# A change to a kernel

A Trainium2 kernel in raw Bass. Each change is traced through the code before it is run; then its result is given, and at the end why.

## The inputs

From the reference program:

~~~python
kernel_name = 'mk_decoder_preln_d1_seqx_r2_1687d3'
~~~

The reference program's inputs, by name, type and shape:

~~~text
x: float32 [16, 100, 512]
ctx_768: float32 [16, 722, 384]
L0_attn_Wq: float32 [512, 512]
L0_attn_bq: float32 [512]
L0_attn_Wk: float32 [512, 512]
L0_attn_bk: float32 [512]
L0_attn_Wv: float32 [512, 512]
L0_attn_bv: float32 [512]
L0_attn_Wo: float32 [512, 512]
L0_attn_bo: float32 [512]
L0_xattn_q_w: float32 [512, 512]
L0_xattn_q_b: float32 [512]
L0_xattn_kv_w: float32 [384, 1024]
L0_xattn_kv_b: float32 [1024]
L0_xattn_proj_w: float32 [512, 512]
L0_xattn_proj_b: float32 [512]
L0_ffn_gate_w: float32 [8, 512]
L0_ffn_gate_b: float32 [8]
L0_ffn_expert_w: float32 [8, 512, 512]
L0_ffn_expert_b: float32 [8, 512]
~~~

## The kernel

This version passes the check below. Parts that the changes do not touch are left out, as marked.

~~~python
from contextlib import ExitStack
import concourse.bass as bass
import numpy as np
from concourse import mybir
F32 = mybir.dt.float32
F16 = mybir.dt.float16
ALU = mybir.AluOpType
ACT = mybir.ActivationFunctionType
AXIS = mybir.AxisListType
P = 128
B, L, D = 16, 100, 512
LC, DC = 722, 384
H, DH = 16, 32
E = 8
T = B * L
KD, KC = D // P, DC // P
HT = P // DH
CT = 6
CW = 128
CLAST = LC - (CT - 1) * CW
LCP = CT * CW
HC = LC // 2
HP = LCP // 2
HV = 2 * DH + 1
VP = HV + 1
PT = 3 * HT * L
GROUPS = H // HT
MSCALE = 2.0 ** -15
WSCALE = 32.0
# ... lines 30 to 33 left out
BANK = 512
KLOW, KHIGH, QLOW, QHIGH = range(4)
PHASES = 5
STEPS = [
# ... lines 38 to 51 left out
    ["T2a", "exp2a", "SO", "CK4"],
    ["T2b", "exp2b", "CK5", "high2a", "low2a", "max_A3", "CK6"],
    ["A3", "OP", "high2b"],
    ["B3", "stats_mid", "max_B3", "CV4", "norm_mid", "CV5", "bias_mid"],
    ["MX3", "X2T", "low2b", "PV1"],
    ["T3a", "exp3a", "stats_x", "CQ", "norm_x", "high3a"],
    ["T3b", "exp3b", "CK7", "split_cq", "PV2", "high3b"],
]
TAIL = ("low3a", "low3b", "PV3", "scale_heads", "TT", "TP")
# ... lines 61 to 67 stand in the diff
EARLY_ROWS = B * L - 2 * L
LATE = 2
TILES = EARLY + LATE
SLOT_TILES = (2 * EARLY_ROWS + E * (P - 1)) // P
SLOTS = SLOT_TILES * P
# ... lines 73 to 76 left out
def turn(t):
    return (sum(tile_rows(t)) - 1) // L + 2
def moved(steps, name, to):
    return [[c for c in step if c != name] + ([name] if h == to else []) for h, step in enumerate(steps)]
# ... lines 81 to 109 stand in the diff
    ([f"ST{j + 2}"] if j + 2 < SLOT_TILES else []) + [f"SM{j}"] + END_EXTRA.get(j + 1, []) for j in range(SLOT_TILES)]
def steps_of(n):
    if n == B - 1:
        return LAST_STEPS
    if n == B:
        return END_STEPS
    every = [list(step) for step in (moved(STEPS, "TP", 7) if n == B - 2 else STEPS)]
    for t in range(EARLY - 1):
        if turn(t) == n:
            for h, name in ((2, "FS"), (3, "FN"), (5, "FX"), (7, "FL")):
                every[h].append(f"{name}{t}")
    extra = GATE_EXTRA if n == B - 2 else {2: ["FG0"], 7: ["BV0", "BV1"]} if n < 0 else {}
    for h, names in extra.items():
        every[h] += names
    return every
# ... lines 125 to 131 stand in the diff
        self.cross, self.prep, self.tail = 0 <= n < B, n < B - 1, n >= 1
        self.steps = [[c for c in step if c[:2] in FFN_KINDS or self._has(c)] for step in steps_of(n)]
        self.order = [c for step in self.steps for c in step if is_chunk(c)]
        self.first = before.first + len(before.order) if before else 0
        self.first_split = before.first_split + sum(c in SPLIT for c in before.order) if before else 0
    def _has(self, name):
        return self.tail if name in TAIL else self.cross if name in CROSS else self.prep
    def bank(self, chunk):
        return (self.done(chunk) - 1) % 4
    def bank_free(self, chunk):
        return self.done(chunk) - 4 if self.done(chunk) > 4 else None
    def done(self, chunk):
        return self.first + self.order.index(chunk) + 1
# ... lines 145 to 153 left out
def build_layer(nc, x, ctx, sWq, sbq, sWk, sbk, sWv, sbv, sWo, sbo, cWq, cbq, cWkv, cbkv, cWp, cbp,
                gW, gb, eW, eb, rope, x2_dram, out):
    with ExitStack() as stack:
        def sb(name, shape, dt=F32):
            return stack.enter_context(nc.sbuf_tensor(name, shape, dt))
        def sem(name):
            return stack.enter_context(nc.semaphore(name))
        bank = sb("bank", [P, 4 * KD * 2 * D + KC * 4 * D + KD * 2 * D + 2 * 2 * KD * LCP + 2 * (4 * PT + P - L)], F16)
# ... lines 162 to 171 left out
        wT_all = bank[:, 0:E * KD * 2 * D].rearrange("p (e k s f) -> p e k s f", e=E, k=KD, s=2)
# ... lines 173 to 221 left out
        psum = stack.enter_context(nc.psum_tensor("psum", [P, 8, BANK], F32))
        score = psum[:, 0:HT]
        filler = [psum[:, b] for b in (6, 7, 4, 5)]
# ... lines 225 to 231 left out
        chunk_ready, chunk_high, chunk_out = sem("chunk_ready"), sem("chunk_high"), sem("chunk_out")
# ... lines 233 to 247 left out
        def split3(pe, out_ap, pairs):
            last = None
            for i, (a, b) in enumerate(pairs):
                for j, (pa, pb) in enumerate(((0, 0), (0, 1), (1, 0))):
                    last = pe.matmul(out_ap, a(pa), b(pb), start=(i == 0 and j == 0),
                                     stop=(i == len(pairs) - 1 and j == 2))
            return last
# ... lines 255 to 262 left out
        xT3 = [early_T if t < EARLY else late_T[t - EARLY] for t in range(TILES)]
# ... lines 264 to 277 left out
        part = ring32["first"], ring32["second"]
        row_sum = ([y_kept[:, i] for i in range(4)] + [cv_all[1].bitcast(F32)[:, i * D:(i + 1) * D] for i in range(6)] +
                   [prob16[1].bitcast(F32)[:, 0:D]])
        STACK = 72
# ... lines 282 to 286 left out
        e_bias_raw = x_norm[1][0:STACK]
# ... lines 288 to 293 left out
        g_raw, g_T, g_bias = sv_space.bitcast(F32)[0:E], sb("g_T", [P, 2, KD, E], F16), sb("g_bias", [P, E])
        gates, picked, first, tie, g_scaled = (
            route_all[:, i * TILES * E:(i + 1) * TILES * E].rearrange("p (t e) -> p t e", e=E) for i in range(5))
        rank = sb("rank", [P, E])
        best = sb("best", [P, TILES])
# ... lines 299 to 305 left out
        slot_f = sb("slot_f", [P, 2, EARLY])
# ... lines 307 to 309 left out
        expert_i = sb("expert_i", [1, SLOT_TILES], mybir.dt.int32)
        after_probs = prob[:].rearrange("p i n -> p (i n)")
        gT_tok = after_probs[0:STACK, 0:TILES * P // 2].bitcast(F16).rearrange("e (t p) -> e t p", t=TILES)
        g_loaded, e_bias_loaded, gates_zeroed = sem("g_loaded"), sem("e_bias_loaded"), sem("gates_zeroed")
        y_loaded = [sem(f"y_loaded{t}") for t in range(TILES)]
        y_stored = sem("y_stored")
        again_loaded = [sem(f"again_loaded{i}") for i in range(4)]
        e_loaded = [sem(f"e_loaded{e}") for e in range(E)]
# ... lines 318 to 325 stand in the diff
        place_consts, picks_ready, first_ready, placed = (
            sem(n) for n in ("place_consts", "picks_ready", "first_ready", "placed"))
        place_step, experts_ready = sem("place_step"), sem("experts_ready")
        ring_zeroed, slots_zeroed = sem("ring_zeroed"), sem("slots_zeroed")
# ... lines 330 to 332 left out
        slot_ready, slot_out = sem("slot_ready"), sem("slot_out")
# ... lines 334 to 337 left out
        y_ready, g_part_set = sem("y_ready"), sem("g_part_set")
        its = {it.n: it for it in iterations()}
# ... lines 340 to 346 left out
        def load_y(sp, t):
# ... lines 348 to 351 left out
            if 2 <= t < EARLY:
                sp.wait_ge(y_stored, 16 * (t - 1))
                sp.wait_ge(chunk_out, its[turn(t - 2)].done(f"FX{t - 2}"))
# ... lines 355 to 357 left out
            sp.wait_ge(f_norm, t + 1)
            sp.dma_start(xn_dram[at:at + n], y_norm[t][0:n]).then_inc(y_stored, 16)
        def load_again(sp, t):
            at, n = tile_rows(t)
# ... lines 362 to 367 stand in the diff
            sp.wait_ge(sum_done, t + 1)
            sp.dma_start(out.rearrange("b l d -> (b l) d")[at:at + n], row_sum[t][0:n])\
              .then_inc(sum_stored[t % 4], 16)
        def load_sum(sp, t):
            sp.dma_start(row_sum[t][0:tile_rows(t)[1]], x2_rows(t)).then_inc(sum_loaded[t], 16)
        def store_late(sp, t):
            at, n = tile_rows(t)
            sp.dma_start(out.rearrange("b l d -> (b l) d")[at:at + n], y[t]).then_inc(late_stored, 16)
        def load_slots(sp, j):
            sp.dma_start(slots[:, j % 4], xs_dram[j * P:(j + 1) * P]).then_inc(slots_loaded[j % 4], 16)
        def store_slots(sp, j):
            sp.wait_ge(slot_out, j + 1)
            sp.dma_start(ys_dram[j * P:(j + 1) * P], slots_out[:, j % 4]).then_inc(slots_stored[j % 4], 16)
        def all_scattered(engine):
            for i in range(4):
                engine.wait_ge(scattered[i], 32 * ((EARLY - i + 3) // 4))
# ... lines 384 to 407 stand in the diff
            else:
                pe.wait_ge(slot_out, j - 3)
            if j == 0:
                pe.wait_ge(experts_ready, 1)
            pe.wait_ge(chunk_out, its[B].done(f"ST{j}"))
            e = pe.value_load(expert_i[0:1, j:j + 1], min_val=0, max_val=E - 1)
            split3(pe, psum[:, j % 4, 0:D], [(lambda p, k=k: slotsT[j % 3][:, p, k],
                                              lambda p, k=k: wT_all[:, bass.ds(e, 1), k, p].rearrange("p e f -> p (e f)"))
                                             for k in range(KD)]).then_inc(slot_ready, 1)
        def act_slots(act, j):
            act.wait_ge(slot_ready, j + 1)
            if j >= 4:
# ... lines 420 to 457 stand in the diff
                dve.wait_ge(g_exp, part + 1)
                step(dve.tensor_reduce(most, g, AXIS.X, ALU.add))
                step(dve.reciprocal(most, most))
                step(dve.tensor_tensor(g, g, over(best), ALU.mult))
            elif stage == 2:
                dve.wait_ge(rank_set, E)
                take_most(g)
                step(dve.tensor_tensor(pick, high, over(best), ALU.is_equal))
                step(dve.scalar_tensor_tensor(low, pick, -4.0, g, ALU.mult, ALU.add))
            else:
                take_most(low)
# ... lines 469 to 475 stand in the diff
            dve.memset(e_bias_raw, 0.0).then_inc(stack_zeroed, 1)
        def dve_stack(dve, part):
            tiles = routed_tiles(part)
# ... lines 479 to 486 stand in the diff
                dve.tensor_copy(gates_stack[:, tiles, DH * i:DH * i + E], gates_high[:, tiles]).then_inc(stacked, 1)
            dve.tensor_tensor(gates_stack[:, tiles, 2 * DH:2 * DH + E], gates[:, tiles], gates_high[:, tiles],
                              ALU.subtract).then_inc(stacked, 1)
        def dve_bias_split(dve):
            dve.wait_ge(e_bias_loaded, 48)
            dve.tensor_copy(e_bias, e_bias_raw).then_inc(eb_high, 1)
            dve.wait_ge(eb_high, 1)
            low = slice(DH, DH + E)
            dve.tensor_tensor(e_bias[low], e_bias_raw[low], e_bias[low], ALU.subtract).then_inc(eb_split, 1)
        def dve_picks(dve):
            tiles = routed_tiles(0)
            dve.tensor_tensor(first_of[:], picked[:, tiles], first[:, tiles], ALU.subtract).then_inc(first_ready, 1)
            dve.wait_ge(place_consts, PLACE_CONSTS)
            rows = tile_rows(EARLY - 1)[1]
            dve.tensor_copy(picked16[:, 0:EARLY - 1], picked[:, 0:EARLY - 1]).then_inc(picks_ready, 1)
            dve.tensor_copy(picked16[0:rows, EARLY - 1], picked[0:rows, EARLY - 1]).then_inc(picks_ready, 1)
        def dve_place(dve, ranks):
            done = [0] if ranks is not None else [10]
            def step(op):
                op.then_inc(place_step, 1)
                done[0] += 1
                dve.wait_ge(place_step, done[0])
# ... lines 509 to 524 left out
            dve.tensor_copy(slot_i[:], slot_f[:]).then_inc(placed, 1)
            assert done[0] == 10
        def place_experts(dve, step):
# ... lines 528 to 531 left out
            for i, pick in enumerate((first_of[:], first[:, routed_tiles(0)])):
                step(dve.tensor_tensor(g_pick[:, i], pick, g_scaled[:, routed_tiles(0)], ALU.mult))
                dve.tensor_reduce(g_part[:, i], g_pick[:, i], AXIS.X, ALU.add).then_inc(g_part_set, 1)
        def ffn_vector(dve):
            def add_parts(t):
                dve.wait_ge(parts_loaded[t], 32)
                s = row_sum[t]
                dve.scalar_tensor_tensor(s, part[0][:, t % 4], g_part[:, 0, t:t + 1], s, ALU.mult, ALU.add)\
                   .then_inc(sum_step, 1)
                dve.wait_ge(sum_step, t + 1)
                dve.scalar_tensor_tensor(s, part[1][:, t % 4], g_part[:, 1, t:t + 1], s, ALU.mult, ALU.add)\
# ... lines 543 to 559 stand in the diff
                pool.wait_ge(placed, 1)
            pool.wait_ge(again_loaded[t % 4], 16 * (t // 4 + 1))
            for i in range(2):
                pool.indirect_dma_start(xs_dram[:, :], bass.IndirectOffsetOnAxis(ap=slot_i[0:n, i, t:t + 1], axis=0),
                                        y_again[t][0:n], None).then_inc(scattered[t % 4], 16)
        def ffn_pool(pool):
            for i in range(4):
                pool.wait_ge(slots_stored[i], 16 * ((SLOT_TILES - i + 3) // 4))
# ... lines 568 to 576 left out
        def ffn_norm(pool, t):
            n = y[t].shape[0]
            if t == EARLY:
                pool.wait_ge(chunk_out, its[B - 1].all_before())
            pool.wait_ge(f_stats, t + 1)
            pool.tensor_scalar(nmean3[0:n, t:t + 1], moments3[0:n, t, 0:1], -1.0, None, ALU.mult).then_inc(f_half, 1)
            pool.tensor_scalar(rstd3[0:n, t:t + 1], moments3[0:n, t, 1:2], EPS, None, ALU.add).then_inc(f_half, 1)
# ... lines 584 to 599 left out
        def sync_iteration(sp, it):
            n = it.n
            if n == 1:
                sp.wait_ge(ring_zeroed, 1)
                sp.dma_start(xs_dram.rearrange("(j p) d -> p j d", p=P),
                             y_kept[:, 0].unsqueeze(1).to_broadcast([P, SLOT_TILES, D])).then_inc(slots_zeroed, 16)
# ... lines 606 to 618 left out
            if it.tail:
                sp.wait_ge(chunk_out, it.done("TP"))
# ... lines 621 to 628 left out
            if n == B - 2:
# ... lines 630 to 632 left out
                sp.wait_ge(chunk_out, it.done(f"FL{EARLY - 1}"))
# ... lines 634 to 639 left out
        def last_loads(sp, it):
            sp.wait_ge(chunk_out, it.all_before())
            sp.wait_ge(exp_done, 2 * GROUPS * (B - 1))
            for e in range(3, E - 1):
# ... lines 644 to 653 stand in the diff
            for j in range(4):
                load_slots(sp, j)
            for j in range(SLOT_TILES):
                if j + 4 < SLOT_TILES:
                    sp.wait_ge(chunk_out, it.done(f"ST{j}"))
                    load_slots(sp, j + 4)
                if j >= 2:
                    store_slots(sp, j - 2)
                if 4 <= j < 4 + EARLY:
                    if j == 4:
                        sp.wait_ge(chunk_out, it.done("PV3"))
# ... lines 665 to 672 stand in the diff
            load_x(sp, 0)
            sp.dma_start(raw[:, 0], sWq.rearrange("(k p) f -> p k f", p=P)).then_inc(raw_loaded[0], 16)
            sp.dma_start(rope_t[:], rope).then_inc(const_loaded, 16)
            for i, b in enumerate((sbq, sbk, cbq, cbkv[0:D], sbv, cbkv[D:2 * D])):
# ... lines 677 to 679 left out
            sp.dma_start(g_bias[:], gb.partition_broadcast(P)).then_inc(const_loaded, 16)
# ... lines 681 to 691 left out
        def pe_chunk(pe, it, name):
# ... lines 693 to 697 left out
            last = None
            kind, i = name[:2], int(name[2:]) if name[2:].isdigit() else 0
            if name in ("X1T", "X2T"):
                pe.wait_ge(norm_done, 2 * m + (1 if name == "X1T" else 2))
                for k in range(KD):
                    last = pe.transpose(f[:, k * L:(k + 1) * L], x_norm[name == "X2T"][0:L, k * P:(k + 1) * P],
                                        ident[0:L, 0:L])
            elif kind == "BV":
# ... lines 706 to 708 left out
                last = split3(pe, f[0:L, 0:D],
                              [(lambda p, k=k: b_value[:, i, p, k:k + 1].to_broadcast([P, L]),
                                lambda p, k=k: w[:, k, p]) for k in range(KD)])
            elif name in ("SQ", "SK", "CQ"):
# ... lines 713 to 716 left out
                for o in range(KD):
                    last = split3(pe, f[:, o * L:(o + 1) * L],
                                  [(lambda p, k=k: w[:, k, p, o * P:(o + 1) * P], lambda p, k=k: xT[:, p, k])
                                   for k in range(KD)])
            elif name == "SV":
                last = split3(pe, f[0:L, 0:D], [(lambda p, k=k: xT[:, p, k], lambda p, k=k: w_self["v"][:, k, p])
                                                for k in range(KD)])
            elif kind == "SS":
# ... lines 725 to 730 left out
                for o in range(KD):
                    for c, (a, b) in enumerate(((QHIGH, KHIGH), (QHIGH, KLOW), (QLOW, KHIGH))):
                        for g, bank in ((i, f), (i + 1, filler[it.bank(other)])):
                            rows = slice(DH * g, DH * (g + 1))
                            last = pe.matmul(bank[0:L, o * L:(o + 1) * L], split_qk[rows, a, o], split_qk[rows, b, o],
                                             start=c == 0, stop=c == 2)
                            if o == KD - 1 and c == 2:
                                last.then_inc(chunk_ready, 1)
                return
            elif kind == "SP":
                pe.wait_ge(s_scaled, 4 * m + i + 1)
                for j in range(4):
                    last = pe.transpose(f[0:L, j * L:(j + 1) * L], s_sc[:, i, j * L:(j + 1) * L], ident[0:L, 0:L])
            elif name == "SO":
                pe.wait_ge(chunk_out, it.done("SP3"))
                for o in range(KD):
                    for j, (pv, pp) in enumerate(((0, 0), (0, 1), (1, 0))):
                        for c in range(HT):
                            last = pe.matmul(f[DH * c:DH * (c + 1), o * L:(o + 1) * L], sv[:, HT * o + c, pv],
                                             s_scT[:, c, (pp * KD + o) * L:(pp * KD + o + 1) * L],
                                             start=j == 0, stop=j == 2)
            elif kind == "MX":
                pe.wait_ge(max_joined, GROUPS * it.n + i + 1)
                last = pe.transpose(f[:, 0:L], c_max[:], ident[0:L, 0:L])
            elif kind == "PV":
                n, odd = (it.n - 1, not it.odd) if i == GROUPS - 1 else (it.n, it.odd)
                pe.wait_ge(prob_low, 2 * (GROUPS * n + i) + 2)
                for c in range(HT):
                    for t in range(CT):
                        r = CLAST if t == CT - 1 else CW
                        for p in range(2):
                            at = ((p * 2 + t // 3) * HT + c) * 3 * L + t % 3 * L
                            last = pe.matmul(f[:, c * HV:(c + 1) * HV], prob16[i % 2][0:r, at:at + P],
                                             cv[odd][0:r, t, HT * i + c, 0:HV],
                                             start=t + p == 0, stop=t + p == CT)
            elif name == "TT":
                pe.wait_ge(c_out_done, it.n)
                for k in range(KD):
                    last = pe.transpose(f[:, k * L:(k + 1) * L], c_out[:, k * P:(k + 1) * P], ident[0:L, 0:L])
            elif name in ("OP", "TP"):
                pe.wait_ge(chunk_out, it.done("SO" if name == "OP" else "TT"))
                w = w_self["o"] if name == "OP" else w_cross["p"]
                rows = oT if name == "OP" else tT
                last = split3(pe, f[0:L, 0:D], [(lambda p, k=k: rows[:, p, k], lambda p, k=k: w[:, k, p])
                                                for k in range(KD)])
            elif kind == "CX":
                pe.wait_ge(ctx_loaded, 16 * 2 * (m + 1))
                k, hf = i // 2, i % 2
                for j in range(3):
                    r = CLAST if 3 * hf + j == CT - 1 else CW
                    last = pe.transpose(f[:, j * CW:j * CW + r], c_raw[0:r, 3 * hf + j, k * P:(k + 1) * P],
                                        ident[0:r, 0:r])
            elif kind == "CK":
# ... lines 784 to 787 left out
                last = split3(pe, f[:, 0:HC],
                              [(lambda p, k=k: w_kv[:, k, p, o * P:(o + 1) * P],
                                lambda p, k=k: cT[:, k, p, hf * HC:(hf + 1) * HC]) for k in range(KC)])
            elif kind == "FG":
                pe.wait_ge(g_loaded, 16)
                for k in range(KD):
                    last = pe.transpose(f[:, k * E:(k + 1) * E], g_raw[:, k * P:(k + 1) * P], ident[0:E, 0:E])
            elif kind == "FW":
                e, k = int(name[2]), int(name[3])
                pe.wait_ge(e_loaded[e], 16)
                for o in range(KD):
                    last = pe.transpose(f[:, o * P:(o + 1) * P], raw_e[e][:, o, k * P:(k + 1) * P], ident[:])
            elif kind == "FX":
                pe.wait_ge(f_norm, i + 1)
                n = y[i].shape[0]
                for k in range(KD):
                    last = pe.transpose(f[:, k * n:(k + 1) * n], y_norm[i][:, k * P:(k + 1) * P], ident[0:n, 0:n])
            elif kind == "ST":
                pe.wait_ge(slots_loaded[i % 4], 16 * (i // 4 + 1))
                for k in range(KD):
# ... lines 808 to 824 stand in the diff
                          start=True, stop=False)
                for t in range(EARLY):
                    last = pe.matmul(f[:, (t + 1) * E:(EARLY + 1) * E].rearrange("p (t e) -> p t e", e=E), ones16[:],
                                     picked16[:, t].unsqueeze(1).to_broadcast([P, EARLY - t, E]),
                                     start=False, stop=t == EARLY - 1)
            elif kind == "FL":
                pe.wait_ge(chunk_out, it.done(f"FX{i}"))
                last = split3(pe, f[0:y[i].shape[0], 0:E],
                              [(lambda p, k=k: xT3[i][:, p, k], lambda p, k=k: g_T[:, p, k]) for k in range(KD)])
            elif kind == "CV":
# ... lines 835 to 838 left out
                last = split3(pe, f[0:r, 0:D],
                              [(lambda p, k=k: cT[:, k, p, i * CW:i * CW + r],
                                lambda p, k=k: w_kv[:, k, p, D:2 * D]) for k in range(KC)])
            last.then_inc(chunk_ready, 1)
        def pe_scores(pe, it, o, hf):
# ... lines 844 to 848 left out
            if hf == 0:
                pe.wait_ge(chunk_out, its[it.n - 1].done(f"CK{2 * o + 1}"))
# ... lines 851 to 856 left out
            for i, (a, b) in enumerate(((0, 0), (0, 1), (1, 0))):
                for c in range(HT):
                    rows = slice(DH * c, DH * (c + 1))
                    last = pe.matmul(score[0:L, c, 0:HC], cq[it.odd][rows, a, o],
                                     split_k[it.odd][rows, b, o, hf * HC:(hf + 1) * HC], start=i == 0, stop=i == 2)
            last.then_inc(score_ready, 1)
        def pe_turned_scores(pe, it, o, part):
            if part == 0:
                pe.wait_ge(chunk_out, it.done(f"MX{o}"))
            else:
                pe.wait_ge(exp_done, 2 * (GROUPS * it.n + o) + 1)
            for j in range(3):
                t = 3 * part + j
                for i, (a, b) in enumerate(((0, 0), (0, 1), (1, 0), (None, None))):
                    for c in range(HT):
                        rows = slice(DH * c, DH * (c + 1))
                        last = pe.matmul(score[:, c, j * L:(j + 1) * L],
# ... lines 874 to 876 left out
            last.then_inc(turned_ready, 1)
# ... lines 878 to 889 left out
        def _(pe):
            pe.wait_ge(ident_done, 2)
            pe.wait_ge(const_loaded, 16 * 10)
            pe.transpose(psum[:, 7, 0:6 * KD], b_rows[:], ident[0:6 * KD, 0:6 * KD]).then_inc(bias_ready_T, 1)
            raw = flat32[:, 0:5 * KD * D].rearrange("p (w k f) -> p w k f", w=5, k=KD)
            for i in range(4 * KD):
# ... lines 896 to 901 left out
                for o in range(KD):
                    last = pe.transpose(psum[:, i % 8, o * P:(o + 1) * P], raw[:, w, o, k * P:(k + 1) * P], ident[:])
                last.then_inc(wT_ready, 1)
# ... lines 905 to 955 left out
        def act_probs_high(act, it, o, part):
            g = GROUPS * it.n + o
            if part == 0 and g >= 2:
                act.wait_ge(chunk_ready, (it if o >= 1 else its[it.n - 1]).done(f"PV{(o - 2) % GROUPS}"))
# ... lines 960 to 962 left out
        def act_iteration(act, it):
            n = it.n
            for h, step in enumerate(it.steps):
                if n < 0 and 1 <= h < 4:
                    w, src, loaded = cross_weights[h - 1]
                    act.wait_ge(loaded, 16)
                    act.activation(w[:, :, 0], src, ACT.Copy, scale=WSCALE).then_inc(w_high, 1)
# ... lines 970 to 994 left out
        def dve_cross_weights(dve, i):
            w, src, _ = cross_weights[i]
            dve.wait_ge(w_high, i + 1)
            dve.scalar_tensor_tensor(w[:, :, 1], src, WSCALE, w[:, :, 0], ALU.mult, ALU.subtract).then_inc(w_low, 1)
        def dve_chunk(dve, it, name):
# ... lines 1000 to 1007 left out
            def low(dst, src, high):
# ... lines 1009 to 1035 left out
            elif name == "OP":
                dve.wait_ge(x_biased, 2 * m + 1)
                if it.tail:
                    dve.wait_ge(chunk_out, it.done("TP"))
# ... lines 1040 to 1065 left out
            elif kind == "FW":
                w = wT_all[:, int(name[2]), int(name[3])]
                op = dve.scalar_tensor_tensor(w[:, 1], f[:, 0:D], WSCALE, w[:, 0], ALU.mult, ALU.subtract)
            elif kind == "FX":
                op = low(xT3[i][:, 1].rearrange("p k t -> p (k t)"), f[:, 0:KD * y[i].shape[0]],
                         xT3[i][:, 0].rearrange("p k t -> p (k t)"))
            elif kind == "ST":
                op = low(slotsT[i % 3][:, 1].rearrange("p k t -> p (k t)"), f[:, 0:KD * P],
                         slotsT[i % 3][:, 0].rearrange("p k t -> p (k t)"))
            elif kind == "FL":
# ... lines 1076 to 1091 stand in the diff
                op = dve.tensor_copy(gT_tok[:, tiles.start:tiles.stop].rearrange("e t p -> e (t p)"),
                                     f[0:STACK, 0:len(tiles) * P])
            elif kind == "BS":
                if i < EARLY:
# ... lines 1096 to 1111 stand in the diff
                op = dve.tensor_copy(best[:, 0:1], slot_f[:, 0, 0:1])
            elif kind == "CV":
                r = CLAST if i == CT - 1 else CW
                op = low(cv_half[odd_m][0:r, i, :, 1], f[0:r, 0:D].rearrange("k (h d) -> k h d", h=H),
                         cv_half[odd_m][0:r, i, :, 0])
            elif kind == "PV":
                heads = f[0:L, 0:HT * HV].rearrange("q (c w) -> q c w", c=HT)
                dve.tensor_reduce(c_out[:, HT * DH * i:HT * DH * (i + 1)].rearrange("q (c d) -> q c d", c=HT),
# ... lines 1120 to 1131 left out
        def dve_stats(dve, src, count):
            if not (count < 1):
                dve.wait_ge(ln_shift, 2 * count)
            dve.bn_stats(stats[0:L], src).then_inc(bn_done, 1)
            dve.wait_ge(bn_done, count + 1)
            dve.bn_aggr(moments[0:L], stats[0:L]).then_inc(stats_done, 1)
        def ffn_stats(dve, t):
# ... lines 1139 to 1141 left out
            else:
                dve.wait_ge(chunk_out, its[B + t - EARLY - 1].done("TP"))
# ... lines 1144 to 1148 left out
        def dve_iteration(dve, it):
            n, m = it.n, it.n + 1
            for h, step in enumerate(it.steps):
                if n < 0 and 1 <= h < 4:
# ... lines 1153 to 1156 left out
                    if h == 3:
                        dve.wait_ge(w_low, 3)
                        for i in range(2):
                            dve.memset(cv[i][:, :, :, 2 * DH:HV], 1.0).then_inc(v_padded, 1)
# ... lines 1161 to 1190 left out
        def dve_self_sums(dve, m, i):
            dve.wait_ge(s_exp, 2 * m + i + 1)
            dve.tensor_reduce(s_sum[:, 8 * i:8 * i + 8],
                              s_sc[:, 2 * i:2 * i + 2].rearrange("q g (j k) -> q (g j) k", j=4),
                              AXIS.X, ALU.add).then_inc(s_sum_done, 1)
# ... lines 1196 to 1205 left out
        def _(dve):
# ... lines 1207 to 1215 left out
            dve.memset(gates, 0.0).then_inc(gates_zeroed, 1)
            for e in range(E):
                dve.memset(rank[:, e:e + 1], float(E - e)).then_inc(rank_set, 1)
# ... lines 1219 to 1227 left out
            for i in range(4 * KD):
                dve.wait_ge(wT_high, i + 1)
                w = w_self["qkvo"[i // KD]]
                dve.scalar_tensor_tensor(w[:, i % KD, 1], psum[:, i % 8], WSCALE, w[:, i % KD, 0],
                                         ALU.mult, ALU.subtract).then_inc(wT_low, 1)
            pipeline(dve, dve_iteration)
            ffn_vector(dve)
        def pool_norm(pool, dst, src, count):
            pool.wait_ge(stats_done, count + 1)
            pool.tensor_scalar(shift[0:L, 0:1], moments[0:L, 0:1], -1.0, None, ALU.mult).then_inc(ln_shift, 1)
            pool.tensor_scalar(shift[0:L, 1:2], moments[0:L, 1:2], EPS, None, ALU.add).then_inc(ln_shift, 1)
            pool.wait_ge(ln_shift, 2 * count + 2)
            pool.tensor_tensor(rstd[0:L], shift[0:L, 1:2], half[0:L], ALU.pow).then_inc(ln_rstd, 1)
            pool.wait_ge(ln_rstd, count + 1)
            pool.tensor_scalar(dst[0:L], src, shift[0:L, 0:1], rstd[0:L, 0:1], ALU.add, ALU.mult)\
                .then_inc(norm_done, 1)
        def pool_bias(pool, src, count, x_bias):
            pool.wait_ge(norm_done, count + 1)
            pool.tensor_tensor(src, src, x_bias[:], ALU.add).then_inc(x_biased, 1)
        def pool_split_q(pool, odd, count):
            pool.tensor_copy(cq[odd][:, 0], tmp_q[:]).then_inc(cq_high, 1)
            pool.wait_ge(cq_high, count + 1)
            pool.tensor_tensor(cq[odd][:, 1], tmp_q[:], cq[odd][:, 0], ALU.subtract).then_inc(cq_split, 1)
        def pool_rotate(pool, it, which, part):
            name = ("SQ", "SK")[which]
            count = 2 * (it.n + 1) + which
            tmp, high, low = ((tmp_q, QHIGH, QLOW), (tmp_k, KHIGH, KLOW))[which]
            rotation = rope_t[:].unsqueeze(1).to_broadcast([P, KD, L])
            if part == 0:
                pool.wait_ge(chunk_out, it.done(name))
                pool.tensor_tensor(split_qk[:, high], tmp[:], rotation, ALU.mult).then_inc(qk_high, 1)
            elif part == 1:
                pool.wait_ge(qk_high, count + 1)
                pool.tensor_tensor(tmp[:], tmp[:], rotation, ALU.mult).then_inc(qk_rotated, 1)
            else:
                pool.wait_ge(qk_rotated, count + 1)
                pool.tensor_tensor(split_qk[:, low], tmp[:], split_qk[:, high], ALU.subtract).then_inc(qk_split, 1)
# ... lines 1265 to 1269 left out
        def pool_self_scale(pool, m, g):
            pool.wait_ge(s_rinv_done, 2 * m + g // 2 + 1)
            probs = s_sc[:, g].rearrange("q (j k) -> q j k", j=4)
            pool.tensor_tensor(probs, probs, s_rinv[:, 4 * g:4 * g + 4].unsqueeze(2).to_broadcast([L, 4, L]),
                               ALU.mult).then_inc(s_scaled, 1)
        def pool_heads_scale(pool, it):
            pool.wait_ge(chunk_out, it.done("PV3"))
# ... lines 1277 to 1380 left out
~~~

## The check

Each version is built for the chip and then run in the instruction-level simulator with its race detector on. The run must end, and the outputs must be finite and agree with the reference within bounds. A version can fail by a data race, a semaphore race, a deadlock, NaN or inf, wrong values, a read of memory that it has not written, or a refusal by the build. The simulator fills memory that was never written with NaN and refuses most reads of bytes that still belong to an earlier tile.

## Change 1, to the kernel above

~~~diff
--- before.py
+++ after.py
@@ -61,7 +61,7 @@
 CROSS = tuple(f"{w}{g}" for w in ("A", "B", "max_A", "max_B", "MX") for g in range(GROUPS)) + ("PV0", "PV1", "PV2") + tuple(
     f"{w}{g}{p}" for w in ("T", "exp", "high", "low") for g in range(GROUPS) for p in "ab" if w != "low" or g < GROUPS - 1)
 CHUNKS = ("X1T", "X2T", "SQ", "SK", "CQ", "SV", "SO", "OP", "TT", "TP")
-CHUNK_KINDS = ("CX", "CK", "CV", "SS", "SP", "MX", "PV", "BV", "FX", "FG", "FW", "FL", "FR", "ST", "GT", "BS", "DD")
+CHUNK_KINDS = ("CX", "CK", "CV", "SS", "SP", "MX", "PV", "BV", "FX", "FG", "FW", "FL", "FR", "ST", "GT", "BS")
 def is_chunk(name):
     return name in CHUNKS or name[:2] in CHUNK_KINDS
 EARLY = 11
@@ -81,29 +81,30 @@
 GATE_EXTRA = {10: ["FS10"], 11: ["FN10"], 12: ["FX10"], 13: ["FL10"], 14: ["RT00", "RE0"], 15: ["RT01"], 16: ["RT02"],
               17: ["RT03", "RP"], 18: ["FR"], 19: ["SC0"]}
 LAST_STEPS = [
-    ["low3a", "A0", "max_A0", "SC1", "FW00", "FW01"],
-    ["B0", "max_B0", "low3b", "FW02", "FW03"],
-    ["MX0", "SC2", "FW10"],
-    ["T0a", "exp0a", "PV3", "FW11", "PL"],
-    ["T0b", "exp0b", "high0a", "GZ", "FW12", "FW13"],
-    ["A1", "max_A1", "low0a", "high0b", "FW20", "FW21"],
-    ["B1", "max_B1", "low0b", "scale_heads", "FW22", "FW23"],
-    ["MX1", "SC3", "FW30", "FW31"],
-    ["T1a", "exp1a", "SC4", "TT", "FW32", "EB"],
-    ["T1b", "exp1b", "high1a", "PV0", "FW33", "FW40", "G30"],
-    ["A2", "max_A2", "low1a", "high1b", "TP", "FS11", "FW41", "FW42"],
-    ["B2", "max_B2", "low1b", "FN11", "FW43", "FW50"],
-    ["MX2", "SC5", "FX11", "FW51", "FW52"],
-    ["T2a", "exp2a", "FL11", "RE1", "SC6", "FW53"],
-    ["T2b", "exp2b", "high2a", "PV1", "DD0", "FW60", "FW61"],
-    ["A3", "max_A3", "low2a", "high2b", "DD1", "FW62"],
-    ["B3", "max_B3", "low2b", "DD2", "FW63", "FW70"],
-    ["MX3", "SC7", "DD3", "FW71"],
-    ["T3a", "exp3a", "SC8", "DD4", "FW72", "FW73", "DD5"],
-    ["T3b", "exp3b", "high3a", "PV2", "high3b", "DD6", "DD7", "G31", "SC9", "SC10"],
+    ["A0", "max_A0", "low3a", "FW00"],
+    ["B0", "max_B0", "low3b"],
+    ["MX0", "FW01", "FW02"],
+    ["T0a", "exp0a", "SC1", "FW03", "FW10"],
+    ["T0b", "exp0b", "PV3", "SC2", "FW11"],
+    ["A1", "max_A1", "high0a", "scale_heads", "SC3", "low0a", "FW12", "FW13"],
+    ["B1", "max_B1", "high0b"],
+    ["MX1", "low0b", "TT", "FW20", "FW21"],
+    ["T1a", "exp1a", "SC4", "TP", "FW22"],
+    ["T1b", "exp1b", "PV0", "SC5", "FW23", "FW30", "GZ"],
+    ["A2", "max_A2", "high1a", "low1a", "FW31", "FW32"],
+    ["B2", "max_B2", "high1b"],
+    ["MX2", "low1b", "FW33", "FW40"],
+    ["T2a", "exp2a", "SC6", "FW41", "FW42"],
+    ["T2b", "exp2b", "PV1", "SC7", "FW43", "FW50"],
+    ["A3", "max_A3", "high2a", "low2a", "FW51", "FW52"],
+    ["B3", "max_B3", "high2b"],
+    ["MX3", "low2b", "FW53", "FW60"],
+    ["T3a", "exp3a", "SC8", "FW61", "FW62"],
+    ["T3b", "exp3b", "PV2", "SC9", "FW63", "FW70", "high3a", "FW71", "high3b", "FW72", "FW73", "SC10", "PL"],
 ]
-END_EXTRA = {2: ["PV3", "scale_heads"], 4: ["GT0"], 5: ["TT"], 6: ["TP", "FS12"], 7: ["GT1", "FN12"], 9: ["FX12"],
-             10: ["FL12"], 11: ["RT20", "RE2"], 12: ["RT21", "GT2"], 13: ["RT22"], 14: ["RT23", "G32"], 16: ["GT3"],
+END_EXTRA = {1: ["EB", "G30"], 2: ["PV3", "scale_heads", "FS11"], 3: ["FN11"], 4: ["GT0"], 5: ["TT", "FX11"],
+             6: ["TP", "FS12"], 7: ["GT1", "FN12", "FL11"], 9: ["FX12"],
+             10: ["FL12"], 11: ["RT10", "RE1"], 12: ["RT11"], 13: ["RT12"], 14: ["RT13", "G31"], 16: ["GT2"], 17: ["GT3"],
              18: ["BS0", "BS1"], 19: ["BS2"], 20: ["BS3", "BS4"], 21: ["BS5"], 22: ["BS6", "BS7"], 23: ["BS8"],
              24: ["BS9", "BS10"], 25: ["BS11", "BS12"]}
 END_STEPS = [["low3a", "low3b", "ST0", "ST1"]] + [
@@ -125,7 +126,7 @@
 SPLIT = ("X1T", "SV", "SP0", "SP1", "SP2", "SP3", "SO", "X2T", "TT") + tuple(
     [f"MX{g}" for g in range(GROUPS)] + [f"CX{c}" for c in range(6)] + ["FG0"] + [f"FW{e}{k}" for e in range(E) for k in range(KD)] + [f"FX{t}" for t in range(TILES)] + [f"CK{c}" for c in range(8)] + [f"CV{c}" for c in range(6)] +
     [f"ST{j}" for j in range(SLOT_TILES)])
-FFN_KINDS = ("FS", "FN", "FX", "FL", "FG", "FW", "FR", "RT", "RE", "RP", "PL", "SC", "ST", "SM", "BV", "GZ", "EB", "G3", "GT", "BS", "DD")
+FFN_KINDS = ("FS", "FN", "FX", "FL", "FG", "FW", "FR", "RT", "RE", "RP", "PL", "SC", "ST", "SM", "BV", "GZ", "EB", "G3", "GT", "BS")
 class Iteration:
     def __init__(self, n, before):
         self.n, self.odd, self.before = n, n % 2 == 1, before
@@ -318,8 +319,7 @@
         f_bn, f_stats, f_half, f_rstd, f_norm = (sem(n) for n in ("f_bn", "f_stats", "f_half", "f_rstd", "f_norm"))
         route, g_exp = sem("route"), sem("g_exp")
         stack_zeroed, stack_high, stacked = sem("stack_zeroed"), sem("stack_high"), sem("stacked")
-        eb_high, eb_split, late_logits, first_late_done = (
-            sem(n) for n in ("eb_high", "eb_split", "late_logits", "first_late_done"))
+        eb_high, eb_split = sem("eb_high"), sem("eb_split")
         y_done = sem("y_done")
         late_stored = sem("late_stored")
         rank_set = sem("rank_set")
@@ -362,6 +362,8 @@
             if t >= 4:
                 sp.wait_ge(scattered[t % 4], 32 * (t // 4))
             sp.dma_start(y_again[t][0:n], xn_dram[at:at + n]).then_inc(again_loaded[t % 4], 16)
+        ORDER = [(e, t) for e in range(E) for t in range(EARLY, TILES)]
+        FIRST_SUM = 3
         PLACE_CONSTS = 8
         def store_sum(sp, t):
             at, n = tile_rows(t)
@@ -384,24 +386,21 @@
         def ffn_sync(sp):
             for t in range(EARLY):
                 store_sum(sp, t)
-                if t == 7:
-                    sp.wait_ge(y_done, E)
-                    store_late(sp, TILES - 1)
+            for t in range(EARLY, TILES):
+                sp.wait_ge(y_done, len(ORDER) - (TILES - 1 - t))
+                store_late(sp, t)
             for i in range(4):
                 sp.wait_ge(sum_stored[i], 16 * ((EARLY - i + 3) // 4))
             sp.wait_ge(late_stored, 16 * LATE)
         def ffn_tensor(pe):
-            for e in range(E):
-                if e < 4:
-                    pe.wait_ge(slot_out, SLOT_TILES - 3 + e)
+            for i, (e, t) in enumerate(ORDER):
+                if i < 4:
+                    pe.wait_ge(slot_out, SLOT_TILES - 3 + i)
                 else:
-                    pe.wait_ge(y_done, e - 3)
-                if e == 0:
-                    pe.wait_ge(chunk_out, its[B].done(f"FX{TILES - 1}"))
-                pe_dense(pe, psum[0:L, (SLOT_TILES + e) % 4, 0:D], e, TILES - 1).then_inc(y_ready, 1)
-        def pe_dense(pe, out_ap, e, t):
-            return split3(pe, out_ap, [(lambda p, k=k: xT3[t][:, p, k], lambda p, k=k: wT_all[:, e, k, p])
-                                       for k in range(KD)])
+                    pe.wait_ge(y_done, i - 3)
+                split3(pe, psum[0:L, (SLOT_TILES + i) % 4, 0:D],
+                       [(lambda p, k=k: xT3[t][:, p, k], lambda p, k=k: wT_all[:, e, k, p])
+                        for k in range(KD)]).then_inc(y_ready, 1)
         def pe_slots(pe, j):
             if j < 4:
                 pe.wait_ge(exp_done, 2 * GROUPS * B)
@@ -420,38 +419,28 @@
                 act.wait_ge(slots_stored[j % 4], 16 * (j // 4))
             act.activation(slots_out[:, j % 4], psum[:, j % 4], ACT.Copy).then_inc(slot_out, 1)
         def routed_tiles(part):
-            return slice(0, EARLY) if part == 0 else slice(EARLY + part - 1, EARLY + part)
-        def route_space(part):
-            if part == 1:
-                f = filler[its[B - 1].bank(f"FL{EARLY}")]
-                return [f[0:L, 8 * E + i * E:8 * E + (i + 1) * E].unsqueeze(1) for i in range(3)]
-            return [a[:, routed_tiles(part)] for a in (gates, first, tie)]
+            return slice(0, EARLY) if part == 0 else slice(EARLY, TILES)
         def act_route(act, part):
             act.wait_ge(route, ROUTED * part + 2)
-            g = route_space(part)[0]
-            act.activation(g, g, ACT.Exp).then_inc(g_exp, 1)
+            act.activation(gates[:, routed_tiles(part)], gates[:, routed_tiles(part)], ACT.Exp).then_inc(g_exp, 1)
         def dve_route(dve, part, stage):
             tiles, count = routed_tiles(part), routed_tiles(part).stop - routed_tiles(part).start
             done = [ROUTED * part + (0, 2, 5, 11)[stage]]
-            r = L if part == 1 else P
             def step(op):
                 op.then_inc(route, 1)
                 done[0] += 1
                 dve.wait_ge(route, done[0])
             def over(a):
-                return a[0:r, tiles].unsqueeze(2).to_broadcast([r, count, E])
+                return a[:, tiles].unsqueeze(2).to_broadcast([P, count, E])
             def take_most(src):
                 step(dve.tensor_reduce(most, src, AXIS.X, ALU.max))
                 step(dve.tensor_tensor(high, src, over(best), ALU.is_ge))
-                step(dve.tensor_tensor(high, high, rank[0:r].unsqueeze(1).to_broadcast([r, count, E]), ALU.mult))
+                step(dve.tensor_tensor(high, high, rank[:].unsqueeze(1).to_broadcast([P, count, E]), ALU.mult))
                 step(dve.tensor_reduce(most, high, AXIS.X, ALU.max))
-            g, high, low = route_space(part)
-            pick, most = picked[0:r, tiles], best[0:r, tiles]
+            g, pick, high, low = gates[:, tiles], picked[:, tiles], first[:, tiles], tie[:, tiles]
+            most = best[:, tiles]
             if stage == 0:
-                if part == 1:
-                    dve.wait_ge(late_logits, 1)
-                else:
-                    dve.wait_ge(chunk_out, its[B if part else B - 2].done(f"FL{tiles.stop - 1}"))
+                dve.wait_ge(chunk_out, its[B if part else B - 2].done(f"FL{tiles.stop - 1}"))
                 step(dve.tensor_reduce(most, g, AXIS.X, ALU.max))
                 step(dve.tensor_tensor(g, g, over(best), ALU.subtract))
             elif stage == 1:
@@ -469,7 +458,7 @@
                 step(dve.tensor_tensor(high, high, over(best), ALU.is_equal))
                 step(dve.tensor_tensor(pick, pick, high, ALU.add))
                 step(dve.tensor_tensor(g, g, pick, ALU.mult))
-                step(dve.tensor_scalar(g_scaled[0:r, tiles], g, 1.0 / WSCALE, None, ALU.mult))
+                step(dve.tensor_scalar(g_scaled[:, tiles], g, 1.0 / WSCALE, None, ALU.mult))
                 assert done[0] == ROUTED * (part + 1)
         def dve_stack_zero(dve):
             dve.memset(gates_stack, 0.0).then_inc(stack_zeroed, 1)
@@ -479,8 +468,6 @@
             dve.wait_ge(route, ROUTED * (part + 1))
             if part == 0:
                 dve.wait_ge(stack_zeroed, 2)
-            if part == 1:
-                dve.wait_ge(chunk_out, its[B - 1].done(f"FL{EARLY}"))
             dve.tensor_copy(gates_high[:, tiles], gates[:, tiles]).then_inc(stack_high, 1)
             dve.wait_ge(stack_high, part + 1)
             for i in range(2):
@@ -543,17 +530,14 @@
                    .then_inc(sum_done, 1)
             dve.wait_ge(chunk_out, ALL_CHUNKS)
             dve.wait_ge(g_part_set, 2)
-            late = y[TILES - 1]
-            for e in range(E):
-                dve.wait_ge(y_ready, e + 1)
-                if e > 0:
-                    dve.wait_ge(y_done, e)
-                dve.scalar_tensor_tensor(late, psum[0:L, (SLOT_TILES + e) % 4, 0:D], g_scaled[0:L, TILES - 1, e:e + 1],
-                                         late, ALU.mult, ALU.add).then_inc(y_done, 1)
-                if e >= 1:
-                    add_parts(e - 1)
-            for t in range(E - 1, EARLY):
-                add_parts(t)
+            for i, (e, t) in enumerate(ORDER):
+                dve.wait_ge(y_ready, i + 1)
+                if i >= LATE:
+                    dve.wait_ge(y_done, i + 1 - LATE)
+                dve.scalar_tensor_tensor(y[t], psum[0:L, (SLOT_TILES + i) % 4, 0:D], g_scaled[0:L, t, e:e + 1], y[t],
+                                         ALU.mult, ALU.add).then_inc(y_done, 1)
+                if FIRST_SUM <= i < FIRST_SUM + EARLY:
+                    add_parts(i - FIRST_SUM)
         def pool_scatter(pool, t):
             n = tile_rows(t)[1]
             if t == 0:
@@ -644,10 +628,9 @@
                 load_expert(sp, e)
             for t in range(4, EARLY):
                 load_again(sp, t)
-                if t == 6:
-                    sp.wait_ge(stack_zeroed, 2)
-                    for i in range(3):
-                        sp.dma_start(e_bias_raw[DH * i:DH * i + E], eb).then_inc(e_bias_loaded, 16)
+            sp.wait_ge(stack_zeroed, 2)
+            for i in range(3):
+                sp.dma_start(e_bias_raw[DH * i:DH * i + E], eb).then_inc(e_bias_loaded, 16)
         def end_loads(sp, it):
             all_scattered(sp)
             sp.wait_ge(chunk_out, its[B - 1].done("FW73"))
@@ -665,8 +648,6 @@
                     load_sum(sp, j - 4)
             for j in range(SLOT_TILES - 2, SLOT_TILES):
                 store_slots(sp, j)
-            sp.wait_ge(chunk_out, it.done("BS11"))
-            store_late(sp, EARLY)
         @block.sync
         def _(sp):
             raw = flat32[:, 0:5 * KD * D].rearrange("p (w k f) -> p w k f", w=5, k=KD)
@@ -808,17 +789,13 @@
                     last = pe.transpose(f[:, k * P:(k + 1) * P], slots[:, i % 4, k * P:(k + 1) * P], ident[:])
             elif kind == "GT":
                 tiles = range(4 * i, min(4 * i + 4, TILES))
-                pe.wait_ge(stacked, 3 * sum(routed_tiles(p).start < tiles.stop for p in range(3)))
+                pe.wait_ge(stacked, 3 * sum(routed_tiles(p).start < tiles.stop for p in range(2)))
                 for t in tiles:
                     last = pe.transpose(f[0:STACK, t % 4 * P:(t % 4 + 1) * P], gates_stack[:, t], ident[:])
             elif kind == "BS":
                 pe.wait_ge(chunk_out, it.done(f"GT{i // 4}"))
                 pe.wait_ge(eb_split, 1)
                 last = pe.matmul(f[:, 0:D], gT_tok[:, i], e_bias, start=True, stop=True)
-            elif kind == "DD":
-                pe.wait_ge(chunk_out, it.done(f"FX{EARLY}"))
-                pe.wait_ge(chunk_out, it.done(f"FW{i}3"))
-                last = pe_dense(pe, f[0:L, 0:D], i, EARLY)
             elif kind == "FR":
                 pe.wait_ge(picks_ready, 2)
                 pe.matmul(f[:, 0:(EARLY + 1) * E], before16[:], picked16[:].rearrange("p t e -> p (t e)"),
@@ -1076,16 +1053,8 @@
                 r = y[i].shape[0]
                 if i == 0:
                     dve.wait_ge(gates_zeroed, 1)
-                if i == EARLY:
-                    g = route_space(1)[0]
-                    dve.scalar_tensor_tensor(g, f[0:r, 0:E].unsqueeze(1), 1.0 / WSCALE, g_bias[0:r].unsqueeze(1),
-                                             ALU.mult, ALU.add).then_inc(late_logits, 1)
-                    for stage in range(4):
-                        dve_route(dve, 1, stage)
-                    op = dve.tensor_copy(gates[0:r, i:i + 1], g)
-                else:
-                    op = dve.scalar_tensor_tensor(gates[0:r, i], f[0:r, 0:E], 1.0 / WSCALE, g_bias[0:r],
-                                                  ALU.mult, ALU.add)
+                op = dve.scalar_tensor_tensor(gates[0:r, i], f[0:r, 0:E], 1.0 / WSCALE, g_bias[0:r],
+                                              ALU.mult, ALU.add)
             elif kind == "GT":
                 tiles = range(4 * i, min(4 * i + 4, TILES))
                 dve.wait_ge(prob_low, 2 * GROUPS * B)
@@ -1096,16 +1065,7 @@
                     dve.wait_ge(sum_loaded[i], 16)
                     op = dve.tensor_tensor(row_sum[i], f[:, 0:D], row_sum[i], ALU.add)
                 else:
-                    if i == EARLY:
-                        dve.wait_ge(first_late_done, E)
                     op = dve.tensor_tensor(y[i], f[0:L, 0:D], y[i], ALU.add)
-            elif kind == "DD":
-                if i > 0:
-                    dve.wait_ge(first_late_done, i)
-                dve.scalar_tensor_tensor(y[EARLY], f[0:L, 0:D], g_scaled[0:L, EARLY, i:i + 1], y[EARLY],
-                                         ALU.mult, ALU.add).then_inc(first_late_done, 1)
-                dve.wait_ge(first_late_done, i + 1)
-                op = dve.tensor_copy(best[:, 0:1], slot_f[:, 0, 0:1])
             elif kind == "FR":
                 dve_place(dve, f[:, 0:(EARLY + 1) * E].rearrange("p (t e) -> p t e", e=E))
                 dve.wait_ge(placed, 1)
~~~

### Trace

1. Hunks in order.
- CHUNK_KINDS and FFN_KINDS lose "DD".
- LAST_STEPS is rewritten: FW, SC, PL, GZ, PV3, TT, TP, scale_heads and several high and low entries move, while DD0–DD7, FS11, FN11, FX11, FL11, EB, RE1 and G30/G31 leave it.
- END_EXTRA takes EB, G30, FS11, FN11, FX11, FL11, RT10–13, RE1 and G31.
- Semaphores `late_logits` and `first_late_done` go.
- ORDER and FIRST_SUM appear.
- `ffn_sync`, `ffn_tensor` and `ffn_vector` run 16 (expert, tile) pairs through PSUM banks 0–3.
- `routed_tiles` has two parts, and routing of tile 11 leaves its filler bank for `gates`, `first`, `tie`.
- The expert-bias loads follow all `load_again` calls.
- The early `store_late(sp, EARLY)`, the GT part count, and the DD, FL and BS special cases change.

2. Constants. EARLY is 11 and TILES 13. EARLY_ROWS is 1600 − 200 = 1400, so SLOT_TILES = (2800 + 1016)//128 = 29. END_STEPS has 30 entries, and the largest END_EXTRA key, 25, fits.

3. Is any chunk lost from LAST_STEPS? FW runs 00, 01, 02, 03, 10, … 73 with all 32 present once. SC1 to SC10 are all there, with SC0 in GATE_EXTRA. A, B, MX, T, exp and high appear for 0–3, low for 0–2, PV0–PV2, then low3a, low3b, PV3, scale_heads, TT, TP. GZ and PL are present; EB and G30 are in END_EXTRA[1]. Nothing is lost or doubled.

4. Order of the attention work. low0b is in step 7 and PV0 in 9; low1b in 12 and PV1 in 14; low2b in 17 and PV2 in 19; low3b in 1 and PV3 in 4. `act_probs_high` for high1a (step 10) waits for PV3 of this iteration (step 4), high2a (15) for PV0 (9), high3a (19) for PV1 (14). Each producer comes earlier.

5. Can the FW writes overtake the weights they replace? `wT_all` spans 8·4·2·512 = 32768 elements of `bank`. The sizes in `bank` are 16384, 6144, 4096, then 12288 for two key buffers, so if laid out in that order expert 7 ends at 32768, exactly the first key buffer. Iteration 15 is odd and prepares no successor. FW00 stays in step 0 and the later FWs move later, so no write is advanced ahead of an older reader, apart from small shifts. The raw expert buffers are laid out in omitted lines.

6. Scatter loop. SC4 in step 8 needs `again_loaded[0]` at 32, from `load_again(4)`, which needs `scattered[0]` at 32, from SC0. For t = 10 the load needs `scattered[2]` at 64, from SC2 (step 4) and SC6 (13), before SC10 (19). There is no cycle here. `load_expert` is left out, and SP runs experts 3–6 first as it did before.

7. Expert bias. GZ in step 9 raises `stack_zeroed` to 2, then SP issues three loads, and EB waits for 48. Does the late load block? SP reaches it after `load_again(10)`, which depends on pool work in LAST only; EB at END step 1 can wait for it. Could FN11 overwrite `x_norm[1]`, should `y_norm[11]` live there? EB precedes FS11 on VectorE, whose queue is strict FIFO, and `dve_bias_split` itself waits on `eb_high`; FN11 then waits `f_stats` at 12. The order EB before FN11 matches the old one.

8. Late tile 11. FS11 (END step 2), FN11 (3), FX11 (5), FL11 (7). `ffn_norm` waits `f_stats` ≥ 12; the FX transpose waits `f_norm` ≥ 12; FL11 waits `it.done("FX11")`, now found in its[B].order. FN12 in step 7 waits `f_stats` 13, made by VectorE after it handled FX11, so even one shared norm buffer would be ordered.

9. Routing part 1. `dve.wait_ge(chunk_out, its[B].done("FL12"))` covers FL11, issued earlier. RT10 and RE1 share step 11; RT11 (12) waits `g_exp` 2. Are rows 100–127 readable? `dve.memset(gates, 0.0)` clears all rows, so exp yields 1 there and every sum is finite. `best`, `first`, `tie` and `picked` are written over 128 rows before they are read. The number of route steps per part is unchanged, so the assert holds.

10. Gate stack. G30 raises `stacked` by 3 at step 1, G31 by 3 at step 14. GT0 and GT1 need 3. GT2 covers tiles 8–11, both starts (0 and 11) are below 12, so 6; it sits in step 16, and GT3 in 17. BS8 is in 23 and BS11, BS12 in 25. VectorE issues G31 after RT13 and also waits `route` at 2·ROUTED.

11. `ffn_tensor`. Trip i=0 uses bank 29%4 = 1, last held by slot tile 25; the wait is `slot_out` 26. i=3 uses bank 0, held by tile 28; the wait is 29. i=4 waits `y_done` 1 and i=15 waits 12, each the reader of the same bank. The removed wait on FX12: who now covers `xT3[12]`? TensorE itself waits for FX12 in FL12, and `pe_slots(28)` waits for chunk ST28, which lies later in the same order. Both `xT3` tiles and `wT_all` are complete.

12. `ffn_vector`. i=0 and i=1 touch y[11] and y[12]; i=2 waits `y_done` 1, i=15 waits 14, so the earlier update of the same tile is complete. BS11 and BS12 precede through ALL_CHUNKS. `add_parts` runs for i=3…13, tiles 0…10, all eleven. `sum_step` reaches t+1 on each call.

13. Stores. `y_done` ≥ 16 − (12 − t): 15 for tile 11, and pair index 14 is (7, 11), so count 15 includes it; 16 for tile 12. Could another increment supply 15 first? One VectorE queue issues them in order and TensorE completes its matmuls in order, so no. `late_stored` ends at 32. SP's earlier `store_sum` needs no late tile.

14. Moved PL. It passes from step 3 to 19, after GZ instead of before it. It feeds `experts_ready`, which `pe_slots(0)` awaits at END step 1, and `g_part_set`. `first[:, 0:11]` and `g_scaled[:, 0:11]` are not rewritten between, since part 1 starts at 11. Does GZ clear anything PL reads? The placement of `gates_stack` and lines 528–531 are left out; the printed lines show no overlap.

15. Forecast. The riskiest new access is the matmul reading `xT3[11]` and `xT3[12]` without the explicit FX12 wait; TensorE's `pe.wait_ge(chunk_out, its[B].done(f"ST{j}"))` closes it. PL after GZ and `load_expert` stay open only in unseen lines. No printed line yields a failure, so a pass is expected.

Verdict before the run: it passes the check (chance of passing: 82 in 100).

### Result

The version passed the check. It also gave the right result on a Trainium2 chip.

## Why change 1 passed

A near version deadlocked:

~~~text
DeadlockException: Deadlock detected!
simulate(): machine quiescent with 13 timeline(s) still parked — deadlock:
  Core 0: DVE waits for PE, PE waits for DVE.
  Core 0: DVE is stuck at I-28410 (EventSemaphore, just before kernel.py:1061): chunk_ready (Sem119) is 814 and must be >= 815. PE I-21780 (Matmult, kernel.py:794) would add 1, but comes 3 instructions after I-21777, where PE is stuck; 29 more instructions would add to it.
  Core 0: PE is stuck at I-21777 (Matmult, kernel.py:794): stacked (Sem192) is 3 and must be >= 6. DVE I-28448 (TensorCopy, kernel.py:474) would add 1, but comes 21 instructions after I-28410, where DVE is stuck; 2 more instructions would add to it.
[cut]
~~~

From that version to this one:

~~~diff
--- before.py
+++ after.py
@@ -105,5 +105,5 @@
 END_EXTRA = {1: ["EB", "G30"], 2: ["PV3", "scale_heads", "FS11"], 3: ["FN11"], 4: ["GT0"], 5: ["TT", "FX11"],
              6: ["TP", "FS12"], 7: ["GT1", "FN12", "FL11"], 9: ["FX12"],
-             10: ["FL12"], 11: ["RT10", "RE1"], 12: ["RT11", "GT2"], 13: ["RT12"], 14: ["RT13", "G31"], 16: ["GT3"],
+             10: ["FL12"], 11: ["RT10", "RE1"], 12: ["RT11"], 13: ["RT12"], 14: ["RT13", "G31"], 16: ["GT2"], 17: ["GT3"],
              18: ["BS0", "BS1"], 19: ["BS2"], 20: ["BS3", "BS4"], 21: ["BS5"], 22: ["BS6", "BS7"], 23: ["BS8"],
              24: ["BS9", "BS10"], 25: ["BS11", "BS12"]}
~~~

The place that could most easily have broken is the order of `"G31"` and `"GT2"` in `END_EXTRA`. `GT2` covers tiles 8 to 11. Both parts start below 12 (0 and 11), so `pe.wait_ge(stacked, 3 * sum(...))` asks for 6. `G30` gives the first 3 and only `G31` gives the rest. This version has `14: ["RT13", "G31"], 16: ["GT2"]`, so VectorE issues `G31` before it waits for `GT2`.

In the near version `GT2` stood in step 12, two steps before `G31`. The message shows PE held at I-21777 with `stacked` at 3 of 6. I-21780, three instructions later, would raise `chunk_ready` to 815; that fits the four transposes of `GT2`, of which the last increments. DVE is held on that 815. Its I-28448, which would raise `stacked`, comes 21 instructions later, and two more would follow. That is likely `G31`, with its two copies and one subtract.

The rule comes from the code and the message; the Trainium skill adds that the VectorE queue is strict FIFO, so `G31` cannot pass the held wait. The near version on a chip: not run.

The trace in hindsight. The forecast was right. The deciding facts are in step 10: `G31` at step 14, `GT2` "in step 16", need 6. It listed them without asking whether VectorE would block on `GT2` before reaching `G31`, which is the near version's cycle. Step 15 instead named the `xT3` reads as the riskiest access.

The recounts hold: 29 slot tiles, `slot_out` 26 and 29, `y_done` 12, 14, 15 and 16, 11 calls of `add_parts`.

Steps 5, 6 and 14 rest partly on left-out lines: the layout of `bank`, `load_expert` and the placement code. The pass leaves no simulator fault there, and the chip run gave the right result.

To carry over. When chunks are rescheduled between two in-order engines, compare the VectorE position of each chunk's hand-over with the VectorE work that feeds the chunk's TensorE wait; the feeding work must be issued first.
